# A change to a kernel

A Trainium2 kernel in Tile for eight cores. Each change is traced through the code before it is run; then its result is given, and at the end why.

## The inputs

From the reference program:

~~~python
kernel_name = 'mk_seq_preln_d1_jaxref_r8_6cd500'
~~~

The reference program's inputs, by name, type and shape, before any split over the cores:

~~~text
L0_attn_x: bfloat16 [4, 512, 256]
L0_attn_Wq: bfloat16 [256, 256]
L0_attn_Wk: bfloat16 [256, 256]
L0_attn_Wv: bfloat16 [256, 256]
L0_attn_Wo: bfloat16 [256, 256]
L0_attn_lq1: bfloat16 [8]
L0_attn_lk1: bfloat16 [8]
L0_attn_lq2: bfloat16 [8]
L0_attn_lk2: bfloat16 [8]
L0_ffn_router_weight: bfloat16 [16, 256]
L0_ffn_e_bias: bfloat16 [16]
L0_ffn_w_up: bfloat16 [16, 256, 128]
L0_ffn_w_down: bfloat16 [16, 128, 256]
L0_ffn_shared_up: bfloat16 [256, 512]
L0_ffn_shared_down: bfloat16 [512, 256]
~~~

## The kernel

This version passes the check below.

~~~python
import math
import ml_dtypes
import numpy as np
import concourse.bass as bass
import concourse.tile as tile
from concourse import mybir
from concourse.libnrt import PhysicalAddress, get_dma_mask_from_physical, logical_to_physical_core_id
BF = mybir.dt.bfloat16
F32 = mybir.dt.float32
I16 = mybir.dt.int16
ALU = mybir.AluOpType
AF = mybir.ActivationFunctionType
AX = mybir.AxisListType
LAMBDA_INIT = 0.8 - 0.6 * math.exp(-0.3 * 12)
EPS = 1e-5
N_WARM = 7
PE_, ACT_, DVE_ = mybir.EngineType.PE, mybir.EngineType.Activation, mybir.EngineType.DVE
def route(k, node, logical):
    first = logical - logical % 8
    phys = [logical_to_physical_core_id(first + r, node, trn_type="TRN2") for r in range(8)]
    masks = []
    for p in phys:
        free = get_dma_mask_from_physical(p, phys[0])
        masks.append(sum(1 << e for e in range(16) if free >> e & 1))
    rank = logical % 8
    assert phys[rank] == k % 128
    return rank, PhysicalAddress.from_phys(phys[0]), masks[rank], sum(m.bit_count() for m in masks)
def input_shard_spec():
    return {"L0_attn_x": (("core_a", "core_b"), None, None)}
def _mask_table():
    k = np.arange(128)[:, None]
    i = np.arange(64)[None, :]
    big = np.float32(3.3895e38)
    keep = [k <= 2 * i + h for h in range(2)]
    tab = [np.stack([np.where(m, big, 0), np.where(m, 0, -3e38)], axis=1) for m in keep]
    return np.stack(tab).astype(ml_dtypes.bfloat16)
def _slow_mask_table():
    i = np.arange(128)[:, None]
    k = np.arange(512)[None, :] - 256
    return np.stack([np.where(k <= 2 * i + h, 0.0, -3e38) for h in range(2)]).astype(np.float32)
SAFE_SCORE = 60.0
SAFE_ROW = (SAFE_SCORE / (8 ** -0.5 * 256 * 1.02)) ** 2 / 8
def kernel(tc, ins, outs):
    nc = tc.nc
    out = outs[0]
    x = ins["L0_attn_x"]
    mask_dram = nc.inline_tensor(_mask_table(), name="mask_tab")
    hv = np.zeros((128, 8), np.float32)
    for p in range(128):
        hv[p, (p % 32) // 8] = 8 ** -0.5
        hv[p, 4 + p // 32] = 1.0
    blk = np.kron(np.eye(16, dtype=np.float32), np.ones((8, 8), np.float32))
    blk_dram = nc.inline_tensor(blk, name="blk_tab")
    slow_mask_dram = nc.inline_tensor(_slow_mask_table().astype(ml_dtypes.bfloat16), name="slow_mask_tab")
    hv_dram = nc.inline_tensor(hv, name="hv_tab")
    tie_dram = nc.inline_tensor((-np.arange(16) * 2.0 ** -22).astype(ml_dtypes.bfloat16)[None], name="tie_tab")
    from contextlib import ExitStack
    with ExitStack() as es:
        cst = es.enter_context(tc.sbuf_pool(name="cst", bufs=1))
        wk = es.enter_context(tc.sbuf_pool(name="wk", bufs=2))
        pp = es.enter_context(tc.sbuf_pool(name="pp", bufs=8))
        psc = es.enter_context(tc.psum_pool(name="psc", bufs=2))
        ppo = es.enter_context(tc.psum_pool(name="ppo", bufs=2))
        pms = es.enter_context(tc.psum_pool(name="pms", bufs=2))
        KM = cst.tile([128, 2, 4, 512], BF, name="KM")
        nc.gpsimd.memset(KM[:, 1, :, 0:256], 0.0)
        nc.gpsimd.memset(KM[:, 0, :, 256:512], 0.0)
        pid = nc.partition_id()
        h = pid % 2
        nc.scalar.preload_act_table_set("natural_log_exp_and_others")
        zt = cst.tile([128, 512], BF, name="zt")
        nc.vector.memset(zt[:], 0.0)
        pz_ = psc.tile([128, 512], F32, name="sc")
        for i in range(N_WARM):
            nc.tensor.matmul(pz_[:], lhsT=zt[:, 0:128], rhs=zt[:], start=True, stop=True)
        xt = cst.tile([128, 4, 256], BF, name="xt")
        xv = x[0].rearrange("(t p) d -> p t d", p=128)
        nc.sync.dma_start(out=xt[:, 0:2], in_=xv[:, 0:2])
        nc.scalar.dma_start(out=xt[:, 2:4], in_=xv[:, 2:4])
        def load_w(name, eng, rows, cols):
            t = cst.tile([128, rows // 128, cols], BF, name=name)
            eng.dma_start(out=t[:], in_=ins[name].rearrange("(k p) c -> p k c", p=128))
            return t
        wq = load_w("L0_attn_Wq", nc.sync, 256, 256)
        wkk = load_w("L0_attn_Wk", nc.scalar, 256, 256)
        hvt = cst.tile([128, 8], F32, name="hvt")
        nc.sync.dma_start(out=hvt[:], in_=hv_dram[:])
        blkt = cst.tile([128, 128], F32, name="blkt")
        nc.scalar.dma_start(out=blkt[:], in_=blk_dram[:])
        wv = load_w("L0_attn_Wv", nc.sync, 256, 256)
        lv = cst.tile([128, 4, 8], BF, name="lv")
        for i, n in enumerate(("L0_attn_lq1", "L0_attn_lk1", "L0_attn_lq2", "L0_attn_lk2")):
            nc.sync.dma_start(out=lv[:, i], in_=ins[n][:].partition_broadcast(128))
        rw = cst.tile([16, 256], BF, name="rw")
        nc.sync.dma_start(out=rw[:], in_=ins["L0_ffn_router_weight"][:, :])
        bias = cst.tile([1, 2, 16], BF, name="bias")
        nc.sync.dma_start(out=bias[:, 0], in_=ins["L0_ffn_e_bias"][:].unsqueeze(0))
        nc.sync.dma_start(out=bias[:, 1], in_=tie_dram[:])
        cm = cst.tile([128, 512], BF, name="cm")
        nc.sync.dma_start(out=cm[:], in_=slow_mask_dram[bass.ds(h, 1)].rearrange("o q k -> (o q) k"))
        ident = cst.tile([128, 128], BF, name="ident")
        nc.gpsimd.memset(ident[:], 1.0)
        nc.gpsimd.affine_select(
            out=ident[:], in_=ident[:], pattern=[[-1, 128]], compare_op=ALU.is_equal,
            fill=0.0, base=0, channel_multiplier=1,
        )
        ones1 = cst.tile([128, 1], BF, name="ones1")
        nc.vector.memset(ones1[:], 1.0)
        epst = cst.tile([128, 1], F32, name="epst")
        nc.vector.memset(epst[:], EPS)
        lnli = cst.tile([128, 1], F32, name="lnli")
        nc.vector.memset(lnli[:], math.log(1.0 - LAMBDA_INIT))
        masks = cst.tile([128, 2, 64], BF, name="masks")
        nc.gpsimd.dma_start(out=masks[:], in_=mask_dram[bass.ds(h, 1)].rearrange("o k s i -> (o k) s i"))
        mask = masks[:, 0]
        VA = cst.tile([128, 4, 16, 17], BF, name="VA")
        nc.gpsimd.memset(VA[:, :, :, 16:17], 1.0)
        PZ = []
        for i in range(2):
            pz = cst.tile([128, 16, 128], BF, name=f"PZ{i}")
            nc.gpsimd.memset(pz[:, :, 0:64], 0.0)
            PZ.append(pz)
        wup = cst.tile([128, 2, 20, 128], BF, name="wup")
        wupv = ins["L0_ffn_w_up"].rearrange("e (k p) i -> p k e i", p=128)
        wo = load_w("L0_attn_Wo", nc.sync, 256, 256)
        for k in range(2):
            nc.sync.dma_start(out=wup[:, k, 0:16], in_=wupv[:, k])
        nc.sync.dma_start(
            out=wup[:, :, 16:20].rearrange("p k e i -> p k (e i)"),
            in_=ins["L0_ffn_shared_up"].rearrange("(k p) i -> p k i", p=128),
        )
        wdn = cst.tile([128, 20, 256], BF, name="wdn")
        nc.sync.dma_start(out=wdn[:, 0:16], in_=ins["L0_ffn_w_down"].rearrange("e i d -> i e d"))
        nc.sync.dma_start(
            out=wdn[:, 16:20], in_=ins["L0_ffn_shared_down"].rearrange("(e i) d -> i e d", i=128)
        )
        xq = cst.tile([128, 2, 256], BF, name="xq")
        xqv = x[0].rearrange("(u p hh) d -> u p hh d", u=2, hh=2)
        for u in range(2):
            nc.gpsimd.dma_start(out=xq[:, u], in_=xqv[u][:, bass.ds(h, 1)].rearrange("p o d -> p (o d)"))
        every = cst.tile([128, 2, 8, 256], BF, name="every")
        def init_every():
            nc.sync.dma_start(
                out=every[:].rearrange("p u (a b) d -> p (u a) (b d)", b=2),
                in_=S0.x2T[:].rearrange("p s k q -> p (s k q)").unsqueeze(1).to_broadcast([128, 8, 512]),
            )
        xT = cst.tile([128, 2, 512], BF, name="xT")
        KT = cst.tile([128, 2, 512], BF, name="KT")
        QM = cst.tile([128, 2, 4, 256], BF, name="QM")
        mv1 = cst.tile([128, 4, 2], F32, name="mv1")
        ln1 = cst.tile([128, 4], F32, name="ln1")
        rs1 = cst.tile([128, 4], F32, name="rs1")
        st1 = cst.tile([128, 4, 6], F32, name="st1")
        def p_stats(t):
            nc.vector.bn_stats(out=st1[:, t], in_=xt[:, t])
        def p_rstd(u):
            for t in (2 * u, 2 * u + 1):
                nc.vector.bn_aggr(out=mv1[:, t], in_=st1[:, t])
            s = slice(2 * u, 2 * u + 2)
            nc.scalar.activation(out=ln1[:, s], in_=mv1[:, s, 1], func=AF.Ln, bias=epst[:])
            nc.scalar.activation(out=rs1[:, s], in_=ln1[:, s], func=AF.Exp, scale=-0.5)
        def p_xhat(u):
            xh = wk.tile([128, 2, 256], BF, name="xh")
            for t in range(2):
                tt = 2 * u + t
                nc.vector.tensor_scalar(
                    out=xh[:, t], in0=xt[:, tt], scalar1=mv1[:, tt, 0:1], scalar2=rs1[:, tt : tt + 1],
                    op0=ALU.subtract, op1=ALU.mult,
                )
            return xh
        def p_T(xh, pt):
            for t in range(2):
                for k in range(2):
                    nc.tensor.transpose(
                        pt[:, k, 128 * t : 128 * t + 128], xh[:, t, 128 * k : 128 * k + 128], ident[:]
                    )
        xTd = xT[:].rearrange("p k (i hh) -> p k i hh", hh=2)
        def p_k(u, c, pk):
            for k in range(2):
                nc.tensor.matmul(
                    pk, lhsT=wkk[:, k, 128 * c : 128 * c + 128], rhs=xT[:, k, 256 * u : 256 * u + 256],
                    start=(k == 0), stop=(k == 1),
                )
        def p_q(u, c, pq):
            for k in range(2):
                nc.tensor.matmul(
                    pq, lhsT=wq[:, k, 128 * c : 128 * c + 128],
                    rhs=xTd[:, k, 128 * u : 128 * u + 128, bass.ds(h, 1)],
                    start=(k == 0), stop=(k == 1),
                )
        def p_q_masked(u, c, pq):
            nc.vector.tensor_tensor(
                out=QM[:, c, :, 128 * u : 128 * u + 128], in0=pq.unsqueeze(1).to_broadcast([128, 4, 128]),
                in1=hvt[:, 0:4].unsqueeze(2).to_broadcast([128, 4, 128]), op=ALU.mult,
            )
        def p_v(u, pool, tag):
            pv = pool.tile([128, 2, 256], F32, name=tag)
            for t in range(2):
                for k in range(2):
                    nc.tensor.matmul(
                        pv[:, t], lhsT=xT[:, k, 256 * u + 128 * t : 256 * u + 128 * t + 128],
                        rhs=wv[:, k], start=(k == 0), stop=(k == 1),
                    )
                if t == 0:
                    yield
            nc.vector.tensor_copy(out=VA[:, 2 * u : 2 * u + 2, :, 0:16], in_=pv[:].rearrange("p t (v e) -> p t v e", e=16))
        gram = cst.tile([128, 2, 2, 128], F32, name="gram")
        gprod = cst.tile([128, 2, 128], BF, name="gprod")
        flag = cst.tile([1, 1], mybir.dt.int32, name="flag")
        def grams():
            pg = psc.tile([128, 2, 2, 128], F32, name="sc")
            for i, w in enumerate((wq, wkk)):
                for c in range(2):
                    for k in range(2):
                        cs = slice(128 * c, 128 * c + 128)
                        nc.tensor.matmul(
                            pg[:, i, c], lhsT=w[:, k, cs], rhs=w[:, k, cs], start=(k == 0), stop=(k == 1)
                        )
            nc.scalar.copy(out=gram[:], in_=pg[:])
        def gram_products():
            nc.gpsimd.tensor_tensor(out=gram[:, 0], in0=gram[:, 0], in1=gram[:, 1], op=ALU.mult)
            nc.gpsimd.tensor_tensor(
                out=gprod[:], in0=gram[:, 0], in1=blkt[:].unsqueeze(1).to_broadcast([128, 2, 128]), op=ALU.mult
            )
        def set_flag():
            pf = pms.tile([1, 256], F32, name="ms")
            nc.tensor.matmul(pf[:], lhsT=ones1[:], rhs=gprod[:].rearrange("p c q -> p (c q)"), start=True, stop=True)
            gmax = wk.tile([1, 1], F32, name="gmax")
            nc.vector.tensor_reduce(out=gmax[:], in_=pf[:], axis=AX.X, op=ALU.max)
            nc.vector.tensor_scalar(out=flag[:], in0=gmax[:], scalar1=SAFE_ROW, scalar2=None, op0=ALU.is_gt)
        xh1 = None
        def prep0():
            nonlocal xh1
            p_stats(0)
            p_stats(1)
            p_rstd(0)
            p_stats(2)
            p_stats(3)
            xh0 = p_xhat(0)
            pt0 = pms.tile([128, 2, 256], BF, name="ms")
            p_T(xh0, pt0)
            p_rstd(1)
            nc.vector.tensor_copy(out=xT[:, :, 0:256], in_=pt0[:])
            grams()
            pk0 = pms.tile([128, 256], F32, name="ms")
            pq0 = ppo.tile([128, 128], F32, name="po")
            p_q(0, 0, pq0[:])
            p_k(0, 0, pk0[:])
            for r in range(4):
                nc.scalar.activation(
                    out=KM[:, 0, r, 0:256], in_=pk0[:], func=AF.Copy, scale=hvt[:, 4 + r : 5 + r],
                )
            p_q_masked(0, 0, pq0[:])
            pk1 = pms.tile([128, 256], F32, name="ms")
            pq1 = ppo.tile([128, 128], F32, name="po")
            p_k(0, 1, pk1[:])
            p_q(0, 1, pq1[:])
            nc.vector.tensor_copy(out=KT[:, 1, 0:256], in_=pk1[:])
            for r in range(4):
                rs_ = slice(32 * r, 32 * r + 32)
                nc.gpsimd.tensor_copy(out=KM[rs_, 1, r, 0:256], in_=KT[rs_, 1, 0:256])
            for _ in p_v(0, psc, "sc"):
                pass
            xh1 = p_xhat(1)
            p_q_masked(0, 1, pq1[:])
        def k_second(c):
            pk = pms.tile([128, 256], F32, name="ms")
            p_k(1, c, pk[:])
            nc.vector.tensor_copy(out=KT[:, c, 256:512], in_=pk[:])
            for r in range(4):
                rs_ = slice(32 * r, 32 * r + 32)
                if c == 0:
                    nc.gpsimd.tensor_copy(out=KM[rs_, c, r, 256:512], in_=KT[rs_, c, 256:512])
                else:
                    nc.vector.tensor_scalar(
                        out=KM[:, c, r, 256:512], in0=KT[:, c, 256:512], scalar1=hvt[:, 4 + r : 5 + r],
                        scalar2=None, op0=ALU.mult,
                    )
        def q_second(c):
            pq = pms.tile([128, 128], F32, name="ms")
            p_q(1, c, pq[:])
            p_q_masked(1, c, pq[:])
        def prep1():
            pt1 = pms.tile([128, 2, 256], BF, name="ms")
            p_T(xh1, pt1)
            nc.vector.tensor_copy(out=xT[:, :, 256:512], in_=pt1[:])
            yield
            q_second(0)
            yield
            for c in range(2):
                k_second(c)
                yield
            yield from p_v(1, pms, "ms")
        att = cst.tile([128, 2, 2, 16, 16], F32, name="att")
        rms_ss = cst.tile([128, 2, 2, 16], F32, name="rms_ss")
        def guarded_attention():
            sl = cst.tile([128, 2, 32, 16], F32, name="sl")
            for _ in p_v(1, pms, "ms"):
                pass
            q_second(1)
            k_second(1)
            KMg = KM[:].rearrange("p c r k -> p (c r) k")
            with tc.For_i(0, 8, 1) as g:
                for u in range(2):
                    nk = 256 * (u + 1)
                    for v in range(4):
                        ps = pms.tile([128, 512], F32, name="ms")
                        nc.tensor.matmul(
                            ps[:, 0:nk],
                            lhsT=QM[:, bass.ds(g // 4, 1), v, 128 * u : 128 * u + 128].rearrange("p o q -> p (o q)"),
                            rhs=KMg[:, bass.ds(g, 1), 0:nk].rearrange("p o k -> p (o k)"), start=True, stop=True,
                        )
                        sm = wk.tile([128, 512], F32, name="sm")
                        nc.vector.tensor_tensor(
                            out=sm[:, 0:nk], in0=ps[:, 0:nk], in1=cm[:, 512 - nk : 512], op=ALU.add
                        )
                        nm = wk.tile([128, 1], F32, name="nm")
                        nc.vector.tensor_reduce(out=nm[:], in_=sm[:, 0:nk], axis=AX.X, op=ALU.max)
                        nc.vector.tensor_scalar(out=nm[:], in0=nm[:], scalar1=-1.0, scalar2=None, op0=ALU.mult)
                        pe = wk.tile([128, 512], BF, name="pe")
                        nc.scalar.activation(out=pe[:, 0:nk], in_=sm[:, 0:nk], func=AF.Exp, bias=nm[:])
                        ptr = pms.tile([128, 4, 128], BF, name="ms")
                        for kb in range(nk // 128):
                            nc.tensor.transpose(ptr[:, kb], pe[:, 128 * kb : 128 * kb + 128], ident[:])
                        pT = wk.tile([128, 4, 128], BF, name="pT")
                        nc.vector.tensor_copy(out=pT[:, 0 : nk // 128], in_=ptr[:, 0 : nk // 128])
                        pos = pms.tile([128, 17], F32, name="ms")
                        for kb in range(nk // 128):
                            nc.tensor.matmul(
                                pos[:], lhsT=pT[:, kb],
                                rhs=VA[:, kb, bass.ds(2 * g + v // 2, 1)].rearrange("p o e -> p (o e)"),
                                start=(kb == 0), stop=(kb == nk // 128 - 1),
                            )
                        rc = wk.tile([128, 1], F32, name="rc")
                        nc.vector.reciprocal(out=rc[:], in_=pos[:, 16:17])
                        nc.vector.tensor_scalar(
                            out=sl[:, u, bass.ds(4 * g + v, 1)].rearrange("p o e -> p (o e)"), in0=pos[:, 0:16],
                            scalar1=rc[:, 0:1], scalar2=None, op0=ALU.mult,
                        )
            for u in range(2):
                sv = sl[:, u].rearrange("p (a s) e -> p a s e", s=2)
                nc.vector.scalar_tensor_tensor(
                    out=att[:, 1, u], in0=sv[:, :, 1], scalar=nlam[:, 0:1], in1=sv[:, :, 0], op0=ALU.mult, op1=ALU.add,
                )
                ssq = wk.tile([128, 16, 16], F32, name="ssq")
                nc.vector.tensor_tensor(out=ssq[:], in0=att[:, 1, u], in1=att[:, 1, u], op=ALU.mult)
                nc.vector.tensor_reduce(out=rms_ss[:, 1, u], in_=ssq[:], axis=AX.X, op=ALU.add)
        nlam = cst.tile([128, 1], F32, name="nlam")
        wrT = cst.tile([128, 2, 16], BF, name="wrT")
        biast = cst.tile([128, 16], F32, name="biast")
        tie = cst.tile([128, 16], F32, name="tie")
        ones_row = cst.tile([1, 128], BF, name="ones_row")
        nc.vector.memset(ones_row[:], 1.0)
        def lam_const():
            lp = cst.tile([128, 2, 8], F32, name="lp")
            lvv = lv[:].rearrange("p (a b) e -> p a b e", b=2)
            nc.vector.tensor_tensor(out=lp[:], in0=lvv[:, :, 0], in1=lvv[:, :, 1], op=ALU.mult)
            ls = cst.tile([128, 2], F32, name="ls")
            nc.vector.tensor_reduce(out=ls[:], in_=lp[:], axis=AX.X, op=ALU.add)
            le = cst.tile([128, 2], F32, name="le")
            nc.scalar.activation(out=le[:], in_=ls[:], func=AF.Exp)
            nc.vector.scalar_tensor_tensor(
                out=nlam[:], in0=le[:, 1:2], scalar=-LAMBDA_INIT, in1=le[:, 0:1],
                op0=ALU.add, op1=ALU.subtract,
            )
        def router_consts():
            pr = pms.tile([128, 2, 16], BF, name="ms")
            for k in range(2):
                nc.tensor.transpose(pr[:, k], rw[:, 128 * k : 128 * k + 128], ident[0:16, 0:16])
            nc.vector.tensor_scalar(out=wrT[:], in0=pr[:], scalar1=-1.0, scalar2=None, op0=ALU.mult)
            pb = pms.tile([128, 2, 16], F32, name="ms")
            for i in range(2):
                nc.tensor.matmul(pb[:, i], lhsT=ones_row[:], rhs=bias[:, i], start=True, stop=True)
            nc.vector.tensor_copy(out=tie[:], in_=pb[:, 1])
            nc.vector.tensor_tensor(out=biast[:], in0=pb[:, 0], in1=tie[:], op=ALU.add)
        y = cst.tile([128, 2, 256], BF, name="y")
        gss = []
        for u in range(2):
            gs = cst.tile([128, 8], F32, name=f"gs{u}")
            nc.gpsimd.memset(gs[:, 4:8], -1e30)
            gss.append(gs)
        def apply_mask(ap, n, pool):
            m = mask.unsqueeze(1).to_broadcast([128, n, 64])
            if not pool:
                nc.vector.tensor_tensor(out=ap, in0=ap, in1=m, op=ALU.min)
            else:
                i = ap.bitcast(I16)
                nc.gpsimd.tensor_tensor(out=i, in0=i, in1=m.bitcast(I16), op=ALU.min)
        pending, last_norms = [], []
        class Half:
            def __init__(self, u, c, order, norms):
                self.u, self.c, self.po = u, c, None
                self.units = [Unit(self, kb, rp) for kb, rp in order]
                self.left = [sum(1 for t in self.units if t.rp in (None, rp)) for rp in range(2)]
                self.norms = norms
            def norm(self, rp, n):
                u, c, po = self.u, self.c, self.po
                hs = slice(8 * rp, 8 * rp + n)
                rec = wk.tile([128, n], F32, name="rec")
                nc.vector.reciprocal(out=rec[:], in_=po[:, hs, 16])
                yield
                on = wk.tile([128, n, 16], F32, name="on")
                nc.vector.tensor_tensor(
                    out=on[:], in0=po[:, hs, 0:16],
                    in1=rec[:].unsqueeze(2).to_broadcast([128, n, 16]), op=ALU.mult,
                )
                yield
                onv = on[:].rearrange("p (a s) e -> p a s e", s=2)
                vs = slice(8 * c + 4 * rp, 8 * c + 4 * rp + n // 2)
                av = att[:, 0, u, vs]
                nc.vector.scalar_tensor_tensor(
                    out=av, in0=onv[:, :, 1], scalar=nlam[:, 0:1], in1=onv[:, :, 0],
                    op0=ALU.mult, op1=ALU.add,
                )
                yield
                if u == 1 and c == 0:
                    yield from self.squares(vs)
            def squares(self, vs):
                u = self.u
                av = att[:, 0, u, vs]
                sq = wk.tile([128, vs.stop - vs.start, 16], F32, name="sq")
                nc.vector.tensor_tensor(out=sq[:], in0=av, in1=av, op=ALU.mult)
                yield
                nc.vector.tensor_reduce(out=rms_ss[:, 0, u, vs], in_=sq[:], axis=AX.X, op=ALU.add)
        class Unit:
            def __init__(self, half, kb, rp):
                self.half, self.kb, self.rp = half, kb, rp
                self.masked = kb >= 2 * half.u
                self.delay = 2
                if self.masked:
                    self.delay = 3
            def scores(self):
                u, c, kb = self.half.u, self.half.c, self.kb
                ks = slice(128 * kb, 128 * kb + 128)
                if self.rp is None:
                    ps = psc.tile([128, 4, 4, 64], F32, name="sc")
                    for r in range(4):
                        nc.tensor.matmul(
                            ps[:, r], lhsT=KM[:, c, r, ks], rhs=QM[:, c, :, 128 * u + 64 : 128 * u + 128],
                            start=True, stop=True,
                        )
                    self.P = PZ[c]
                    P = self.P[:, :, 64:128]
                    nc.scalar.activation(out=P, in_=ps[:].rearrange("p r v q -> p (r v) q"), func=AF.Exp)
                else:
                    ps = psc.tile([128, 2, 512], F32, name="sc")
                    for rr in range(2):
                        nc.tensor.matmul(
                            ps[:, rr], lhsT=KM[:, c, 2 * self.rp + rr, ks],
                            rhs=QM[:, c, :, 128 * u : 128 * u + 128], start=True, stop=True,
                        )
                    self.P = pp.tile([128, 8, 128], BF, name="P")
                    nc.scalar.activation(
                        out=self.P[:].rearrange("p a q -> p (a q)"),
                        in_=ps[:].rearrange("p a n -> p (a n)"), func=AF.Exp,
                    )
            def mask(self):
                if self.rp is None:
                    apply_mask(self.P[:, :, 64:128], 16, self.half.u == 1 or self.half.c == 0)
                elif self.masked:
                    apply_mask(self.P[:, :, 0:64], 8, self.half.u == 1)
            def pv(self):
                H = self.half
                first = H.po is None
                if first:
                    H.po = ppo.tile([128, 16, 17], F32, name="po")
                rps = (0, 1) if self.rp is None else (self.rp,)
                for rp in rps:
                    for j in range(8):
                        hd = 8 * rp + j
                        nc.tensor.matmul(
                            H.po[:, hd], lhsT=self.P[:, hd if self.rp is None else j],
                            rhs=VA[:, self.kb, 8 * H.c + hd // 2],
                            start=first, stop=True, skip_group_check=True,
                        )
                        first = False
                    H.left[rp] -= 1
                if H.u == H.c == 1:
                    for rp in range(2):
                        if H.left[rp] == 0 and rp not in H.norms:
                            H.norms.append(rp)
                            last_norms.append(H.norm(rp, 8))
                elif H.left == [0, 0]:
                    pending.append(H.norm(0, 16))
        def att_scale(S, u):
            lnr = wk.tile([128, 16], F32, name="lnr")
            nc.scalar.activation(out=lnr[:], in_=rms_ss[:, bass.ds(sel, 1), u].rearrange("p o v -> p (o v)"), func=AF.Ln, scale=1.0 / 16, bias=epst[:])
            yield
            rr_ = wk.tile([128, 16], F32, name="rr_")
            nc.scalar.activation(out=rr_[:], in_=lnr[:], func=AF.Exp, scale=-0.5, bias=lnli[:])
            an = S.an = wk.tile([128, 16, 16], BF, name="an")
            nc.vector.tensor_tensor(
                out=an[:], in0=att[:, bass.ds(sel, 1), u].rearrange("p o v e -> p (o v) e"), in1=rr_[:].unsqueeze(2).to_broadcast([128, 16, 16]), op=ALU.mult
            )
        class St:
            pass
        def post_a(S, u):
            S.u = u
            S.tail = u == 1
            pool, tag = pms, "ms"
            if u == 0:
                for _ in halves[0].squares(slice(0, 16)):
                    pass
                yield
            yield from att_scale(S, u)
            anf = S.an[:].rearrange("p v e -> p (v e)")
            yield
            pa = pool.tile([128, 2, 128], BF, name=tag)
            for k in range(2):
                nc.tensor.transpose(pa[:, k], anf[:, 128 * k : 128 * k + 128], ident[:])
            aT = wk.tile([128, 2, 128], BF, name="aT")
            if S.tail:
                yield
            nc.vector.tensor_copy(out=aT[:], in_=pa[:])
            yield
            pw = pool.tile([128, 256], F32, name=tag)
            for k in range(2):
                nc.tensor.matmul(pw[:], lhsT=aT[:, k], rhs=wo[:, k], start=(k == 0), stop=(k == 1))
            if S.tail:
                yield
            x1 = S.x1 = wk.tile([128, 256], F32, name="x1")
            nc.vector.tensor_tensor(out=x1[:], in0=pw[:], in1=xq[:, u], op=ALU.add)
            st = wk.tile([128, 6], F32, name="st")
            mv = wk.tile([128, 2], F32, name="mv")
            nc.vector.bn_stats(out=st[:], in_=x1[:])
            nc.vector.bn_aggr(out=mv[:], in_=st[:])
            yield
            xh = wk.tile([128, 2, 256], BF, name="x2hl")
            nc.vector.tensor_scalar(out=xh[:, 0], in0=x1[:], scalar1=mv[:, 0:1], scalar2=None, op0=ALU.subtract)
            ln = wk.tile([128, 1], F32, name="ln")
            nc.scalar.activation(out=ln[:], in_=mv[:, 1:2], func=AF.Ln, bias=epst[:])
            nc.vector.scalar_tensor_tensor(
                out=xh[:, 1], in0=x1[:], scalar=mv[:, 0:1], in1=xh[:, 0], op0=ALU.subtract, op1=ALU.subtract,
            )
            yield
            rs = wk.tile([128, 1], F32, name="rs")
            nc.scalar.activation(out=rs[:], in_=ln[:], func=AF.Exp, scale=-0.5)
            rs2 = S.rs2 = wk.tile([128, 1], F32, name="rs2")
            nc.scalar.activation(out=rs2[:], in_=ln[:], func=AF.Exp, scale=-1.0)
            x2T = S.x2T = wk.tile([128, 2, 2, 128], BF, name="x2T")
            yield
            if S.tail:
                for s in range(2):
                    px = pool.tile([128, 2, 128], BF, name=tag)
                    for k in range(2):
                        nc.tensor.transpose(px[:, k], xh[:, s, 128 * k : 128 * k + 128], ident[:])
                    if s == 0:
                        nc.scalar.copy(out=x2T[:, s], in_=px[:])
                    else:
                        nc.vector.tensor_copy(out=x2T[:, s], in_=px[:])
                    yield
            else:
                px = pool.tile([128, 2, 2, 128], BF, name=tag)
                for s in range(2):
                    for k in range(2):
                        nc.tensor.transpose(px[:, s, k], xh[:, s, 128 * k : 128 * k + 128], ident[:])
                nc.vector.tensor_copy(out=x2T[:], in_=px[:])
                yield
            plg = pool.tile([128, 16], F32, name=tag)
            for i, (s, k) in enumerate(((0, 0), (0, 1), (1, 0), (1, 1))):
                nc.tensor.matmul(plg[:], lhsT=x2T[:, s, k], rhs=wrT[:, k], start=(i == 0), stop=(i == 3))
            ex = wk.tile([128, 16], F32, name="ex")
            nc.scalar.activation(out=ex[:], in_=plg[:], func=AF.Exp, scale=rs[:, 0:1])
            S.ex = ex
        def router(S):
            scr = wk.tile([128, 16], F32, name="scr")
            nc.vector.tensor_scalar(out=S.ex[:], in0=S.ex[:], scalar1=1.0, scalar2=None, op0=ALU.add)
            yield
            nc.vector.reciprocal(out=scr[:], in_=S.ex[:])
            yield
            s4 = wk.tile([128, 4, 4, 4], F32, name="s4")
            nc.vector.tensor_tensor(
                out=s4[:], in0=scr[:].rearrange("p (g o e) -> p g o e", g=4, o=1).to_broadcast([128, 4, 4, 4]),
                in1=biast[:].rearrange("p (g o e) -> p g o e", g=4, o=1).to_broadcast([128, 4, 4, 4]), op=ALU.add,
            )
            yield
            s4f = s4[:].rearrange("p g o e -> p g (o e)")
            rot = s4f[:, :, 0:15].rearrange("p g (r c) -> p g r c", c=5)
            prs = wk.tile([128, 4, 2, 4], F32, name="prs")
            nc.vector.tensor_tensor(
                out=prs[:], in0=rot[:, :, 0:1, 0:4].to_broadcast([128, 4, 2, 4]), in1=rot[:, :, 1:3, 0:4], op=ALU.add
            )
            yield
            gs = gss[S.u]
            nc.vector.tensor_reduce(
                out=gs[:, 0:4], in_=prs[:].rearrange("p g d e -> p g (d e)"), axis=AX.X, op=ALU.max
            )
            yield
            g8 = wk.tile([128, 8], F32, name="g8")
            nc.vector.max(out=g8[:], in_=gs[:])
            yield
            ms_ = wk.tile([128, 4, 4], F32, name="ms_")
            nc.vector.scalar_tensor_tensor(
                out=ms_[:], in0=gs[:, 0:4].unsqueeze(2).to_broadcast([128, 4, 4]), scalar=g8[:, 1:2],
                in1=s4f[:, :, 0:4], op0=ALU.is_ge, op1=ALU.mult,
            )
            yield
            msf = ms_[:].rearrange("p a b -> p (a b)")
            nc.vector.tensor_tensor(out=msf, in0=msf, in1=tie[:], op=ALU.add)
            yield
            m8 = wk.tile([128, 8], F32, name="m8")
            nc.vector.max(out=m8[:], in_=msf)
            yield
            cb = S.cb = wk.tile([128, 16], BF, name="cb")
            den = wk.tile([128, 1], F32, name="den")
            nc.vector.scalar_tensor_tensor(
                out=cb[:], in0=msf, scalar=m8[:, 1:2], in1=scr[:], op0=ALU.is_ge, op1=ALU.mult,
                accum_out=den[:],
            )
            yield
            nc.vector.tensor_scalar(out=den[:], in0=den[:], scalar1=1e-20, scalar2=None, op0=ALU.add)
            yield
            nc.vector.reciprocal(out=den[:], in_=den[:])
            yield
            w = S.w = wk.tile([128, 1], F32, name="w")
            nc.vector.tensor_tensor(out=w[:], in0=den[:], in1=S.rs2[:], op=ALU.mult)
        class Moe:
            def __init__(self, S):
                self.S, self.q, self.r, self.a, self.ph, self.pc, self.cbt = S, {}, {}, {}, {}, {}, {}
                self.started = False
                self.pd = ppo.tile([128, 2, 256], F32, name="po")
            def up(self, c):
                ph = self.ph[c] = psc.tile([128, 4, 128], F32, name="sc")
                for e in range(4):
                    for k in range(2):
                        nc.tensor.matmul(
                            ph[:, e], lhsT=wup[:, k, 4 * c + e], rhs=self.S.x2T[:, 0, k],
                            start=(k == 0), stop=(k == 1),
                        )
            def relu(self, c):
                r = self.r[c] = wk.tile([128, 4, 128], BF, name="r", bufs=6)
                nc.scalar.activation(out=r[:], in_=self.ph[c][:], func=AF.Relu)
            def square(self, c, eng):
                q = self.q[c] = wk.tile([128, 4, 128], BF, name="q", bufs=10)
                r = self.r[c]
                if eng is nc.scalar:
                    eng.activation(out=q[:], in_=r[:], func=AF.Square)
                else:
                    eng.tensor_tensor(out=q[:], in0=r[:], in1=r[:], op=ALU.mult)
            def bc(self, c):
                pool, tag = (pms, "ms") if self.S.tail else (psc, "sc")
                pc = self.pc[c] = pool.tile([128, 4, 128], F32, name=tag)
                for e in range(4):
                    i = 4 * c + e
                    nc.tensor.matmul(
                        pc[:, e], lhsT=self.S.cb[:, i : i + 1].to_broadcast([128, 128]), rhs=ident[:],
                        start=True, stop=True,
                    )
            def evac(self, c):
                t = self.cbt[c] = wk.tile([128, 4, 128], BF, name="cbt", bufs=5)
                nc.scalar.copy(out=t[:], in_=self.pc[c][:])
            def mult(self, c):
                a = self.a[c] = wk.tile([128, 4, 128], BF, name="a", bufs=4)
                nc.vector.tensor_tensor(
                    out=a[:], in0=self.q[c][:], in1=(self.cbt[c] if c in self.cbt else self.pc[c])[:], op=ALU.mult
                )
            def down(self, c):
                a, j = (self.q, 1) if c == 4 else (self.a, 0)
                for e in range(4):
                    nc.tensor.matmul(
                        self.pd[:, j], lhsT=a[c][:, e], rhs=wdn[:, 4 * c + e], start=not self.started, stop=(e == 3),
                        skip_group_check=True,
                    )
                    self.started = True
            def x1s(self):
                S = self.S
                t = S.x1s = wk.tile([128, 256], F32, name="x1s")
                nc.vector.scalar_tensor_tensor(
                    out=t[:], in0=self.pd[:, 1], scalar=S.rs2[:, 0:1], in1=S.x1[:], op0=ALU.mult, op1=ALU.add,
                )
            def y(self):
                S = self.S
                nc.vector.scalar_tensor_tensor(
                    out=y[:, S.u], in0=self.pd[:, 0], scalar=S.w[:, 0:1], in1=S.x1s[:], op0=ALU.mult, op1=ALU.add,
                )
        F = lambda kb: [(kb, 0), (kb, 1)]
        halves = [
            Half(0, 0, F(0) + [(1, None)], []),
            Half(0, 1, [(1, None)] + F(0), []),
            Half(1, 0, F(1) + F(0) + F(2) + [(3, None)], []),
            Half(1, 1, [(3, None)] + F(2) + F(1) + F(0), []),
        ]
        units = [t for H in halves for t in H.units]
        S0, S1 = St(), St()
        p1, a0, r0 = prep1(), post_a(S0, 0), router(S0)
        sel = None
        def guard():
            nonlocal sel
            unsafe = nc.values_load(flag[:], min_val=0, max_val=1)
            sel = nc.values_load(flag[:], engines=[ACT_, DVE_], min_val=0, max_val=1)
            with tc.If(unsafe > 0, preferred_fallthrough_block=False):
                guarded_attention()
        steps = {
            0: [gram_products], 1: [lam_const, p1], 3: [p1, set_flag], 4: [p1], 6: [router_consts], 9: [guard, a0],
            10: [a0, lambda: q_second(1), p1], 11: [a0, p1], 12: [p1, a0], 13: [a0], 14: [a0], 15: [a0, a0], 16: [a0], 17: [r0] * 4,
            18: [r0] * 4, 19: [init_every],
        }
        done = set()
        def go(g, n=1):
            for _ in range(n):
                next(g, None)
        def up(m, c, eng):
            m.relu(c)
            m.square(c, eng)
        def emit_pv(i):
            for H in halves:
                for t in H.units:
                    j = units.index(t)
                    if j not in done and j + t.delay <= i:
                        done.add(j)
                        t.pv()
                if any(units.index(t) not in done for t in H.units):
                    break
        def norm_ops(n):
            while pending and n:
                n -= 1
                if next(pending[0], 0) == 0:
                    pending.pop(0)
        def slot(i, t):
            t.scores()
            emit_pv(i)
            norm_ops(1)
            for f in steps.get(i, []):
                if callable(f):
                    f()
                else:
                    next(f, None)
                norm_ops(1)
            norm_ops(100)
            t.mask()
        with tc.manual_schedule(engines={PE_, ACT_, DVE_, mybir.EngineType.Pool}):
            prep0()
            for i, t in enumerate(units):
                slot(i, t)
            m0 = Moe(S0)
            a1, r1 = post_a(S1, 1), router(S1)
            V, P, A = nc.vector, nc.gpsimd, nc.scalar
            emit_pv(20)
            n0 = last_norms[0]
            m0.up(4)
            up(m0, 4, P)
            for _ in range(3):
                go(n0)
                go(r0)
            emit_pv(21)
            n1 = last_norms[1]
            m0.up(0)
            up(m0, 0, P)
            go(n1)
            go(r0)
            go(n1)
            go(r0)
            go(n1)
            m0.up(1)
            m0.relu(1)
            for _ in halves[3].squares(slice(8, 16)):
                pass
            go(a1)
            m0.square(1, V)
            m0.up(2)
            go(a1)
            up(m0, 2, P)
            m0.bc(0)
            go(a1)
            m0.evac(0)
            m0.up(3)
            up(m0, 3, P)
            go(a1)
            go(a1)
            m0.bc(1)
            m0.evac(1)
            m0.mult(0)
            m0.bc(2)
            m0.evac(2)
            m0.down(4)
            m0.bc(3)
            go(a1)
            go(a1)
            go(a1)
            go(a1)
            m0.down(0)
            m0.evac(3)
            m0.mult(1)
            go(a1)
            m1 = Moe(S1)
            m1.up(4)
            go(a1)
            m0.x1s()
            up(m1, 4, P)
            m1.up(0)
            up(m1, 0, P)
            m0.down(1)
            m1.up(2)
            up(m1, 2, A)
            go(r1, 4)
            m0.mult(2)
            m1.up(1)
            up(m1, 1, P)
            go(r1, 4)
            m0.mult(3)
            m0.down(2)
            m1.up(3)
            m1.down(4)
            m1.relu(3)
            go(r1, 2)
            m1.bc(0)
            m1.bc(2)
            m1.evac(0)
            m1.evac(2)
            m1.x1s()
            go(r1, 3)
            m1.mult(0)
            m0.down(3)
            m1.bc(1)
            m1.evac(1)
            m1.square(3, A)
            m1.mult(2)
            m1.bc(3)
            m1.evac(3)
            m1.down(0)
            m1.down(2)
            m0.y()
            m1.mult(1)
            m1.mult(3)
            m1.down(1)
            m1.down(3)
            m1.y()
        assert not pending
        ov = out.rearrange("b (u p hh) d -> u p b (hh d)", u=2, hh=2)
        with tc.collective(replica_groups=[list(range(8))], shared_outs=[every[:]], sems=2) as cc:
            for u in range(2):
                for arm in tc.SwitchCoreId([mybir.EngineType.Pool], n=256):
                    rank, root, mask_, total = route(int(arm), arm.node_id_4, arm.logical)
                    cc.remote_dma(
                        every[:, u, rank], y[:, u], remote_sem=cc.sems[u], pid=root.pnc,
                        routing_id=root.rid, dma_engine_mask=mask_,
                    )
                    if rank == 0:
                        cc.wait_inc(cc.sems[u], total, acquire=[every[:, u]])
            for u in range(2):
                (nc.sync, nc.scalar)[u].dma_start(
                    out=ov[u], in_=every[:, u].rearrange("p (b hh) d -> p b (hh d)", hh=2)
                )
~~~

## The check

Each version is built for the chip and then run in the instruction-level simulator with its race detector on. The run must end, and the outputs must be finite and agree with the reference within bounds. A version can fail by a data race, a semaphore race, a deadlock, NaN or inf, wrong values, a read of memory that it has not written, or a refusal by the build. The simulator fills memory that was never written with NaN and refuses most reads of bytes that still belong to an earlier tile. Tile gives a tile its slot at its first write; tiles of one tag take their slots in the order in which the code first writes them, while other ready work may be reordered; a deadlock over slots is found when the kernel is built.

## Change 1, to the kernel above

~~~diff
--- before.py
+++ after.py
@@ -519,20 +519,41 @@
             if S.tail:
                 yield
             x1 = S.x1 = wk.tile([128, 256], F32, name="x1")
-            nc.vector.tensor_tensor(out=x1[:], in0=pw[:], in1=xq[:, u], op=ALU.add)
-            st = wk.tile([128, 6], F32, name="st")
-            mv = wk.tile([128, 2], F32, name="mv")
-            nc.vector.bn_stats(out=st[:], in_=x1[:])
-            nc.vector.bn_aggr(out=mv[:], in_=st[:])
-            yield
             xh = wk.tile([128, 2, 256], BF, name="x2hl")
-            nc.vector.tensor_scalar(out=xh[:, 0], in0=x1[:], scalar1=mv[:, 0:1], scalar2=None, op0=ALU.subtract)
             ln = wk.tile([128, 1], F32, name="ln")
-            nc.scalar.activation(out=ln[:], in_=mv[:, 1:2], func=AF.Ln, bias=epst[:])
-            nc.vector.scalar_tensor_tensor(
-                out=xh[:, 1], in0=x1[:], scalar=mv[:, 0:1], in1=xh[:, 0], op0=ALU.subtract, op1=ALU.subtract,
-            )
-            yield
+            if S.tail:
+                sm1 = wk.tile([128, 2], F32, name="sm1")
+                nc.vector.scalar_tensor_tensor(
+                    out=x1[:], in0=pw[:], scalar=1.0, in1=xq[:, u], op0=ALU.mult, op1=ALU.add, accum_out=sm1[:, 0:1],
+                )
+                nm = wk.tile([128, 1], F32, name="nm1")
+                nc.vector.tensor_scalar(out=nm[:], in0=sm1[:, 0:1], scalar1=-1.0 / 256, scalar2=None, op0=ALU.mult)
+                yield
+                nc.vector.tensor_scalar(out=xh[:, 0], in0=x1[:], scalar1=nm[:, 0:1], scalar2=None, op0=ALU.add)
+                junk = wk.tile([128, 256], F32, name="junk")
+                nc.scalar.activation(
+                    out=junk[:], in_=x1[:], func=AF.Square, bias=nm[:], accum_out=sm1[:, 1:2],
+                )
+                nc.vector.scalar_tensor_tensor(
+                    out=xh[:, 1], in0=x1[:], scalar=nm[:, 0:1], in1=xh[:, 0], op0=ALU.add, op1=ALU.subtract,
+                )
+                yield
+                nc.scalar.activation(out=ln[:], in_=sm1[:, 1:2], func=AF.Ln, scale=1.0 / 256, bias=epst[:])
+            else:
+                nc.vector.tensor_tensor(out=x1[:], in0=pw[:], in1=xq[:, u], op=ALU.add)
+                st = wk.tile([128, 6], F32, name="st")
+                mv = wk.tile([128, 2], F32, name="mv")
+                nc.vector.bn_stats(out=st[:], in_=x1[:])
+                nc.vector.bn_aggr(out=mv[:], in_=st[:])
+                yield
+                nc.vector.tensor_scalar(
+                    out=xh[:, 0], in0=x1[:], scalar1=mv[:, 0:1], scalar2=None, op0=ALU.subtract
+                )
+                nc.scalar.activation(out=ln[:], in_=mv[:, 1:2], func=AF.Ln, bias=epst[:])
+                nc.vector.scalar_tensor_tensor(
+                    out=xh[:, 1], in0=x1[:], scalar=mv[:, 0:1], in1=xh[:, 0], op0=ALU.subtract, op1=ALU.subtract,
+                )
+                yield
             rs = wk.tile([128, 1], F32, name="rs")
             nc.scalar.activation(out=rs[:], in_=ln[:], func=AF.Exp, scale=-0.5)
             rs2 = S.rs2 = wk.tile([128, 1], F32, name="rs2")
@@ -618,9 +639,9 @@
             def __init__(self, S):
                 self.S, self.q, self.r, self.a, self.ph, self.pc, self.cbt = S, {}, {}, {}, {}, {}, {}
                 self.started = False
-                self.pd = ppo.tile([128, 2, 256], F32, name="po")
-            def up(self, c):
-                ph = self.ph[c] = psc.tile([128, 4, 128], F32, name="sc")
+                self.pd = None
+            def up(self, c, pool=psc):
+                ph = self.ph[c] = pool.tile([128, 4, 128], F32, name="ms" if pool is pms else "sc")
                 for e in range(4):
                     for k in range(2):
                         nc.tensor.matmul(
@@ -637,8 +658,14 @@
                     eng.activation(out=q[:], in_=r[:], func=AF.Square)
                 else:
                     eng.tensor_tensor(out=q[:], in0=r[:], in1=r[:], op=ALU.mult)
+            def relu2(self, c):
+                q = self.q[c] = wk.tile([128, 4, 128], BF, name="q", bufs=10)
+                p = self.ph[c]
+                nc.vector.scalar_tensor_tensor(
+                    out=q[:], in0=p[:], scalar=0.0, in1=p[:], op0=ALU.max, op1=ALU.mult,
+                )
             def bc(self, c):
-                pool, tag = (pms, "ms") if self.S.tail else (psc, "sc")
+                pool, tag = (pms, "ms") if self.S.tail and c in (0, 2) else (psc, "sc")
                 pc = self.pc[c] = pool.tile([128, 4, 128], F32, name=tag)
                 for e in range(4):
                     i = 4 * c + e
@@ -656,6 +683,8 @@
                 )
             def down(self, c):
                 a, j = (self.q, 1) if c == 4 else (self.a, 0)
+                if self.pd is None:
+                    self.pd = ppo.tile([128, 2, 256], F32, name="po")
                 for e in range(4):
                     nc.tensor.matmul(
                         self.pd[:, j], lhsT=a[c][:, e], rhs=wdn[:, 4 * c + e], start=not self.started, stop=(e == 3),
@@ -693,8 +722,12 @@
         steps = {
             0: [gram_products], 1: [lam_const, p1], 3: [p1, set_flag], 4: [p1], 6: [router_consts], 9: [guard, a0],
             10: [a0, lambda: q_second(1), p1], 11: [a0, p1], 12: [p1, a0], 13: [a0], 14: [a0], 15: [a0, a0], 16: [a0], 17: [r0] * 4,
-            18: [r0] * 4, 19: [init_every],
+            18: [r0] * 4, 19: [init_every, lambda: up04()],
         }
+        m0 = Moe(S0)
+        def up04():
+            m0.up(4, pms)
+            m0.relu2(4)
         done = set()
         def go(g, n=1):
             for _ in range(n):
@@ -732,94 +765,95 @@
             prep0()
             for i, t in enumerate(units):
                 slot(i, t)
-            m0 = Moe(S0)
             a1, r1 = post_a(S1, 1), router(S1)
             V, P, A = nc.vector, nc.gpsimd, nc.scalar
             emit_pv(20)
             n0 = last_norms[0]
-            m0.up(4)
-            up(m0, 4, P)
+            m0.up(0, pms)
+            up(m0, 0, P)
+            m0.up(1)
+            m0.relu(1)
             for _ in range(3):
                 go(n0)
                 go(r0)
             emit_pv(21)
             n1 = last_norms[1]
-            m0.up(0)
-            up(m0, 0, P)
+            m0.up(2)
+            up(m0, 2, P)
+            m0.up(3, pms)
+            up(m0, 3, P)
+            s0, s1 = halves[3].squares(slice(8, 12)), halves[3].squares(slice(12, 16))
+            go(n1)
+            go(s0)
+            go(n1)
+            go(s0)
             go(n1)
             go(r0)
-            go(n1)
+            go(s1)
             go(r0)
-            go(n1)
-            m0.up(1)
-            m0.relu(1)
-            for _ in halves[3].squares(slice(8, 16)):
-                pass
+            go(s1)
+            m0.down(4)
+            m0.bc(0)
+            m0.bc(1)
             go(a1)
             m0.square(1, V)
-            m0.up(2)
-            go(a1)
-            up(m0, 2, P)
-            m0.bc(0)
+            m0.x1s()
             go(a1)
             m0.evac(0)
-            m0.up(3)
-            up(m0, 3, P)
-            go(a1)
-            go(a1)
-            m0.bc(1)
+            go(a1)
             m0.evac(1)
+            m0.bc(2)
             m0.mult(0)
-            m0.bc(2)
+            go(a1)
             m0.evac(2)
-            m0.down(4)
+            go(a1)
             m0.bc(3)
-            go(a1)
-            go(a1)
-            go(a1)
-            go(a1)
-            m0.down(0)
             m0.evac(3)
             m0.mult(1)
+            m0.down(0)
+            go(a1)
+            m0.down(1)
+            go(a1)
+            go(a1)
+            go(a1)
+            m0.mult(2)
             go(a1)
             m1 = Moe(S1)
             m1.up(4)
-            go(a1)
-            m0.x1s()
-            up(m1, 4, P)
+            m1.relu(4)
+            m1.square(4, P)
+            go(a1)
+            m0.mult(3)
             m1.up(0)
             up(m1, 0, P)
-            m0.down(1)
+            m0.down(2)
             m1.up(2)
             up(m1, 2, A)
+            m0.down(3)
             go(r1, 4)
-            m0.mult(2)
             m1.up(1)
             up(m1, 1, P)
+            m0.y()
             go(r1, 4)
-            m0.mult(3)
-            m0.down(2)
             m1.up(3)
             m1.down(4)
             m1.relu(3)
             go(r1, 2)
             m1.bc(0)
             m1.bc(2)
+            m1.bc(1)
             m1.evac(0)
             m1.evac(2)
             m1.x1s()
             go(r1, 3)
             m1.mult(0)
-            m0.down(3)
-            m1.bc(1)
             m1.evac(1)
+            m1.bc(3)
             m1.square(3, A)
             m1.mult(2)
-            m1.bc(3)
             m1.evac(3)
             m1.down(0)
             m1.down(2)
-            m0.y()
             m1.mult(1)
             m1.mult(3)
             m1.down(1)
~~~

### Trace

1. The diff, hunk by hunk.
 - `post_a`: the tail (u = 1) takes its mean and variance from `accum_out` columns of the new `sm1`, with `nm1` and `junk`; u = 0 keeps `bn_stats`.
 - `Moe.__init__`, `down`: `pd` (tag `po`) is made lazily.
 - `Moe.up`: the pool may be `pms`, tag `ms`.
 - `relu2`: new; one Vector instruction makes `q` from `ph`.
 - `bc`: for m1, c = 1 and 3 move to `sc`.
 - `steps[19]` gains `up04`; `m0` is created earlier.
 - Tail sequence: reordered, with the squares split into 8:12 and 12:16.

2. Tail statistics. Does each reader have a writer? `sm1[:, 0:1]` is written by the `x1` instruction, then `nm` = -sum/256, then `xh[:, 0]` = x1 + nm. Square with `bias=nm[:]` writes `junk` and `sm1[:, 1:2]`; Ln with `scale=1.0 / 256` reads that column. The value is var + EPS, as `mv[:, 1:2]` with `epst` gave. The Vector operand `pw` is the only PSUM input, since `xq` is in SBUF. Tile orders the accumulator writes against their readers through tile accesses. Closed by `scale=1.0 / 256, bias=epst[:]`.

3. Yield count for a1. The tail yields at lnr, after `att_scale`, before the aT copy, after it, after pw, after nm, after `xh[:, 1]`, after x2T, and after each px: 10, so 11 calls finish it. The new sequence calls `go(a1)` once after the squares, once after `x1s`, after `evac(0)`, after `mult(0)`, after `evac(2)`, after `down(0)`, after `down(1)`, twice more, after `mult(2)`, and after `m1.square(4, P)`: 11. `m1.up(4)` stands after call 10, and `x2T[:, 0]` is written by call 9. Closed.

4. Squares. Does s0 read `att` before n0 writes it? Units are 3+3+7+7 = 20, and the last two are (0,0) and (0,1). `emit_pv(20)` finishes rp 0, so n0 covers 8:12; its three `go(n0)` reach the `av` write. s0 follows. n1 covers 12:16, and its third `go(n1)` precedes both `go(s1)`. Two calls each run multiply and reduce. All of this stands before the first `go(a1)`, which reads `rms_ss`. Closed.

5. Router counts. r0 needs 13 calls: 4 + 4 + 3 + 2 = 13. `cb` appears at call 10, before `m0.bc(0)`. r1 has 4 + 4 + 2 + 3 = 13, with `cb` at the tenth, before `m1.bc(0)`. `S0.w` exists before `m0.y()`. Closed.

6. Slots of `sc` (two): m0.up1, up2, bc0, bc1, bc2, bc3, then m1.up4, up0, up2, up1, up3, bc1, bc3. Does any first write precede in code the last read of the tile two places back? bc0 needs `relu(1)`, bc1 needs relu of up2, bc2 needs `evac(0)`, bc3 needs `evac(1)`, m1.up4 needs `evac(2)`, up0 needs `evac(3)`; up2 needs `m1.relu(4)`; up1, up3 and bc1 each need a relu emitted earlier; bc3 needs `m1.relu(3)`. Every reader stands earlier. No cycle.

7. Slots of `ms` (two): m0.up4, up0, up3, pa, pw, px, px, plg, m1.bc0, bc2. up3 needs `relu2(4)`, emitted in `up04`; pa needs relu of up0; pw needs relu of up3; px needs the aT copy; bc0 and bc2 need the second px copy and `ex`. Earlier `ms` tiles end with a0's plg, read by `ex` at step 16. No cycle. An `up` tile is 4·128·4 = 2048 bytes, one bank, so eight banks in all still hold (4 for `sc`, 2 for `po`, 2 for `ms`).

8. Slots of `po`: pq0 and pq1 of `prep0`, four half tiles, then m0's and m1's `pd`. Within `pd`, the first matmul has start True on column block 1, clearing the bank's bits; later blocks overwrite where the bit is clear and then add. Closed by `start=not self.started`.

9. `wk` rings. `cbt` has 5: m1.evac(2) is the sixth and reuses m0's first, read by `m0.mult(0)`. `a` has 4: m1.mult(0) reuses m0's a0, read by `m0.down(0)`. `r` has 6 and now gets nine tiles: the seventh (m1.relu(2)) reuses r0, the eighth r1, both squared. `q` has exactly ten. Growth in SBUF is about 2 KiB for `junk`, small.

10. `relu2`. The lines are `p = self.ph[c]` and `out=q[:], in0=p[:], scalar=0.0, in1=p[:], op0=ALU.max, op1=ALU.mult`. `ph[4]` comes from `pool.tile` with `pms`, a `psum_pool`. So are both tensor inputs in PSUM? Yes, in0 and in1 are one PSUM tile. The Trainium skill (PSUM) states that a VectorE instruction may take at most one tensor input from PSUM, and that given two, trn2 reads the second as zeros and reports no error; only pointer scalars and the match-value pairs are exempt. The `scalar=0.0` is an immediate, and in1 is a tensor. Being the same access pattern as in0 is not among the exemptions. The result is max(p, 0)·0 = 0 for all of `q[4]`.

11. Who reads `q[4]`? `m0.down(4)` takes `(self.q, 1) if c == 4`, so `pd[:, 1]` is zero. `m0.x1s()` adds `pd[:, 1]`·rs2 to x1. Chunk 4 holds `L0_ffn_shared_up` and `L0_ffn_shared_down`, so the shared expert vanishes from every row of half u = 0. m1 still uses `m1.relu(4)` and `m1.square(4, P)`, so half 1 is right. Finite values; no NaN.

12. Could the build stop it first? Nothing printed checks the operand, and the skill says that no error is reported. A builder's check is possible but not shown. A simulator that computes both operands faithfully would instead give right numbers; that is not shown either.

13. Weighing. Ordering, slots, counts and statistics all close. The one fault, certain on every schedule by the stated rule, is the double PSUM input of `relu2`, which removes the shared expert from half the output rows. The forecast is wrong values, with a refusal by the build as the next likeliest.

Verdict before the run: it gives wrong values (chance of passing: 27 in 100).

### Result

The version was refused by the build.

~~~text
AssertionError: scalar_tensor_tensor: in0 and in1 cannot both be in PSUM; an instruction reads at most one non-scalar input from PSUM (copy one to SBUF first)
~~~

## Trying a fix

Step 10 names it: `relu2` passes the `pms` tile as `in0=p[:]` and `in1=p[:]`. The builder's message refuses those two PSUM inputs. The repair rectifies once into an SBUF `r` tile and squares that tile on the same engine. No other printed instruction pairs two PSUM tensors.

~~~diff
--- before.py
+++ after.py
@@ -662,7 +662,7 @@
                 q = self.q[c] = wk.tile([128, 4, 128], BF, name="q", bufs=10)
                 p = self.ph[c]
-                nc.vector.scalar_tensor_tensor(
-                    out=q[:], in0=p[:], scalar=0.0, in1=p[:], op0=ALU.max, op1=ALU.mult,
-                )
+                r = self.r[c] = wk.tile([128, 4, 128], BF, name="r", bufs=6)
+                nc.vector.tensor_scalar(out=r[:], in0=p[:], scalar1=0.0, scalar2=None, op0=ALU.max)
+                nc.vector.tensor_tensor(out=q[:], in0=r[:], in1=r[:], op=ALU.mult)
             def bc(self, c):
                 pool, tag = (pms, "ms") if self.S.tail and c in (0, 2) else (psc, "sc")
~~~

The first instruction now reads one PSUM tensor and the second reads only SBUF. The `r` ring of 6 again carries ten tiles: the seventh to tenth reuse m0's chunks 4, 0, 1 and 2, whose squares all stand earlier. Bytes and PSUM slots do not grow. The risk left is a second fault in the new tail statistics or order, which the build never reached; the traced counts and slots close. Chance of passing: 86 in 100.

The patched version was refused by the build.

~~~text
(TensorTensor: I-309)Source Kernel "test_kernel:timed_kernel"File "kernel.py",line 388 [ERROR] [NCC_EBIR039] Integer operation min with dtype int16 not supported on Pool engine - This operation/dtype combination is not supported on Pool engine. Bitwise ops (and, or, xor, not) are only supported on DVE for 32-bit integers. abs_value_int is a unary op and not valid for TensorTensor.
~~~

### A second try, on top of the first

The first try cured its fault: the PSUM assertion is gone and the back end now reads the program. Its message names `TensorTensor` I-309 at line 388, integer `min` with dtype int16 on Pool. Counted back from the hunk header, line 388 is the `nc.gpsimd.tensor_tensor` in `apply_mask` whose operands are `bitcast(I16)`; nothing else in the kernel uses `I16`. No line of change 1 writes it, and the same line stands in the version that passed, so what now sets the refusal off is not visible. The repair must compute the same minimum with a supported operation. The Vector branch beside it does this on bfloat16 for half 0, chunk 1. The exponentials are non-negative, so both forms give equal values. All masks go there; a floating Pool `min` would rest on unshown support.

~~~diff
--- before.py
+++ after.py
@@ -382,9 +382,5 @@
         def apply_mask(ap, n, pool):
             m = mask.unsqueeze(1).to_broadcast([128, n, 64])
-            if not pool:
-                nc.vector.tensor_tensor(out=ap, in0=ap, in1=m, op=ALU.min)
-            else:
-                i = ap.bitcast(I16)
-                nc.gpsimd.tensor_tensor(out=i, in0=i, in1=m.bitcast(I16), op=ALU.min)
+            nc.vector.tensor_tensor(out=ap, in0=ap, in1=m, op=ALU.min)
         pending, last_norms = [], []
         class Half:
~~~

No int16 operation is left on Pool, and the remaining form already stands in the passing kernel. Each mask still follows its exponential and precedes its `pv` in code, so the Vector order closes no cycle, and no tile or byte is added. The main risk is that the passing version held the refused line too: another refusal, or a fault in the new order that was never simulated, may stand behind this message. Chance of passing: 62 in 100.

The patched version passed the check.

The passing run confirms the two patches together: `relu2` squares an SBUF tile, and no mask runs on Pool. The result was not run on a chip. The first patch cures the PSUM fault and gives up the fused instruction. The second gives up Pool's share of the masks; Vector already took both chunks of half 0 at `kb` 0, not just chunk 1. The last two runs differ only in this hunk, so it is what removed the int16 refusal; they do not show what set that refusal off, since the starting kernel passed with the same int16 line.

## Why change 1 failed

The deciding rule comes from the builder's message: "an instruction reads at most one non-scalar input from PSUM". The Trainium skill's PSUM page gives the same limit for VectorE, and that both inputs are the same tile makes no exception. Before change 1, `relu` on ScalarE carried chunk 4 out of PSUM, so the square had two SBUF inputs.

The second message gives another rule: Pool has no integer `min` on int16. It does not explain why the starting kernel passed, because the same instruction with the same shapes stands there and neither change 1 nor the first patch touches it. A fault of change 1 behind that message is therefore not shown. The second patch satisfies the stated rule with a bfloat16 `min` on Vector, which gives the same values on non-negative numbers.

On a chip. The build refuses this version, so no program exists and nothing reaches a chip.

The trace in hindsight. Step 10 found the right lines and the right limit. Step 12 went wrong: "Nothing printed checks the operand, and the skill says that no error is reported." That sentence of the PSUM page is about what trn2 does with such an instruction; it does not say what the builder accepts. Step 12 did allow for a builder's check, and step 13 put a refusal second, but steps 11 and 13 followed zeros in `q[4]` to lost shared-expert terms in a program that was never built.

The printed check counts "a refusal by the build" among the failures. Both `in0=p[:]` and `in1=p[:]` are visibly PSUM when the instruction is traced, so an operand that breaks a stated engine limit had a place where it could be stopped before any value existed.

The recounted calls, slots and ring sizes in steps 3 to 9 stand, and the patched version passed with that order. The trace did not name the int16 refusal of the next run, and could not have drawn it from the change, which leaves `apply_mask` as it was.

To carry over. For each Vector instruction of two tensor inputs that a change writes, above all one that takes in a copy-out of PSUM, check which memory each input lies in, counting the same tile twice as two. A chip page's "no error" for an illegal operand does not show that the builder lets it through, so weigh a build refusal first.
